# A change to a kernel

A Trainium2 kernel in raw Bass. Each change is traced through the code before it is run; then its result is given, and at the end why.

## The inputs

The reference program's inputs, by name, type and shape:

~~~text
x: float32 [2, 1024, 256]
ctx_512: float32 [2, 77, 128]
g_xattn: float32 [2]
g_ffn: float32 [2]
L0_xattn_Wq: float32 [256, 256]
L0_xattn_bq: float32 [256]
L0_xattn_Wk: float32 [128, 256]
L0_xattn_bk: float32 [256]
L0_xattn_Wv: float32 [128, 256]
L0_xattn_bv: float32 [256]
L0_ffn_w1: float32 [256, 1024]
L0_ffn_b1: float32 [1024]
L0_ffn_w2: float32 [1024, 256]
L0_ffn_b2: float32 [256]
L1_xattn_Wq: float32 [256, 256]
L1_xattn_bq: float32 [256]
L1_xattn_Wk: float32 [128, 256]
L1_xattn_bk: float32 [256]
L1_xattn_Wv: float32 [128, 256]
L1_xattn_bv: float32 [256]
L1_xattn_Wo: float32 [256, 256]
L1_xattn_bo: float32 [256]
L1_ffn_wg: float32 [256, 8]
L1_ffn_w1: float32 [8, 256, 1024]
L1_ffn_b1: float32 [8, 1024]
L1_ffn_w2: float32 [8, 1024, 256]
L1_ffn_b2: float32 [8, 256]
~~~

## The kernel

This version passes the check below. Parts that the changes do not touch are left out, as marked.

~~~python
from contextlib import ExitStack
import concourse.bass as bass
from concourse import mybir
F32 = mybir.dt.float32
F32R = mybir.dt.float32r
BF16 = mybir.dt.bfloat16
I32 = mybir.dt.int32
U32 = mybir.dt.uint32
ALU = mybir.AluOpType
ACT = mybir.ActivationFunctionType
AX_X = mybir.AxisListType.X
P = 128
GRID8 = 1.5 * 2.0 ** 15
GRID0 = 1.5 * 2.0 ** 23
STEP = 0.25
STEP_UNITS = 64
LN_EPS = 1e-5
GATE_EPS = 1e-9
ORDER = [0, 1, 2, 3, 5, 6, 7, 8, 4, 9]
ROUNDS = ([(0, c) for c in range(4)] + [(1, c) for c in range(4)]
          + [(2, 0), (2, 1), (2, 2), (3, 0), (2, 3), (3, 1), (3, 2), (3, 3), (3, 4)])
PIECES = [(0, 4), (4, 4), (8, 4), (12, 3), (15, 1)]
LAG = 3
def bcast(ap, shape):
    return ap.to_broadcast(shape)
def flamingo_gated_two_layers(nc, x, ctx_512, g_xattn, g_ffn,
                              Wq0, bq0, Wk0, bk0, Wv0, bv0, w1_0, b1_0, w2_0, b2_0,
                              Wq1, bq1, Wk1, bk1, Wv1, bv1, Wo1, bo1, wg, w1, b1, w2, b2, out):
    B, S, D = x.shape
    KEYS, CD = ctx_512.shape[1:]
    FF = w1_0.shape[1]
    NE = wg.shape[1]
    TOK = B * S
    NT = TOK // P
    NC = NT // 4
    KD = D // P
    PAIRS = FF // (2 * P)
    HEADS, HD = 16, D // 16
    HH = HEADS // KD
    HK = HH * KEYS
    KJ = -(-HK // P)
    CAP = 2 * TOK // NE
    SLOT_TILES = NE * CAP // P
    KP = KEYS + 1
    NB_PAIRS = NC * PAIRS
    RING = 2 * PAIRS
# ... lines 47 to 50 left out
    normed_rows = nc.dram_tensor("normed_rows", [TOK, D], F32).ap()
    normed_tiles = normed_rows.rearrange("(t p) d -> p t d", p=P)
    with ExitStack() as ctx:
        def sb(name, shape, dt=F32):
            return ctx.enter_context(nc.sbuf_tensor(name, shape, dt))
        def sem(name):
            return ctx.enter_context(nc.semaphore(name))
# ... lines 58 to 66 left out
        tmp = sb("tmp", [P, 8192])
        kv = sb("kv", [P, 2 * 2 * HK])
        Vblk = sb("Vblk", [P, KJ, 4, P + HH])
        wq_hi = sb("wq_hi", [P, KD, D], F32R)
        wq_lo = sb("wq_lo", [P, KD, D], F32R)
# ... lines 72 to 77 left out
        NBR = 8 + 8 * NE + 8
        biasT = sb("biasT", [P, NBR])
        ident = sb("ident", [P, P])
        tri = sb("tri", [P, P], BF16)
        ones_bf = sb("ones_bf", [P, P], BF16)
        gates = sb("gates", [P, 4])
        tg = sb("tg", [P, 4])
        minus_half = sb("minus_half", [P, 4])
        small = sb("small", [P, 32])
        st = sb("st", [P, 2, 4, 6])
        mv = sb("mv", [P, 2, 4, 2])
        ve = sb("ve", [P, 2, 4])
        rstd = sb("rstd", [P, 2, 4])
        neg_mean = small[:, 20:28].rearrange("p (s i) -> p s i", s=2)
        slot_gate = sb("slot_gate", [P, SLOT_TILES])
        src_idx = sb("src_idx", [P, SLOT_TILES], I32)
        dst_idx = sb("dst_idx", [P, SLOT_TILES], I32)
        PS = ctx.enter_context(nc.psum_tensor("PS", [P, 8, 512], F32))
        B1_0, B1, BK0, BQ0, BQ1, BK1 = 0, 8, 8 + 8 * NE, 10 + 8 * NE, 12 + 8 * NE, 14 + 8 * NE
        def view(a, *shape):
            n = 1
            for s in shape:
                n *= s
            v = tmp[:, a:a + n]
            names = " ".join(f"d{i}" for i in range(len(shape)))
            if len(shape) == 1:
                return v
            return v.rearrange(f"p ({names}) -> p {names}", **{f"d{i}": s for i, s in enumerate(shape)})
        at = [0]
        def take(*shape):
            n = 1
            for s in shape:
                n *= s
            v = view(at[0], *shape)
            at[0] += n
            return v
# ... lines 114 to 140 left out
        aB = view(0, 2, 2, 512)
        kB = view(2048, 2, 2, 512)
        g0B = view(4096, 2, 2, 512)
        hB = view(6144, 2, 2, 512)
        eC = view(0, 2, HEADS, KEYS)
        eT = view(2464, 2 * KJ, P)
        qT = view(5024, KD, 512)
        conc = view(6048, 2, D)
        concT = view(6560, 2, KD, P)
        yC = view(7072, 2, D)
        nmaxC = view(7584, 2, HEADS)
        recC = view(7616, 2, HEADS)
        lgT = view(7648, 512)
        Kblk = kv[:, :].rearrange("p (a b n) -> p a b n", a=2, b=2)
        r_at = [3744]
        def small_take(*shape):
            n = 1
            for d in shape:
                n *= d
            v = view(r_at[0], *shape)
            r_at[0] += n
            return v
# ... lines 163 to 195 left out
        T = PS[:, 0:2, :]
        H = PS[:, 2:6, :].rearrange("p (s f) n -> p s f n", s=2)
        O = PS[:, 6:8, :].rearrange("p b (t d) -> p (b t) d", d=D)
        ST = PS[0:KP, 2, :]
        SA = PS[:, 3, 0:4 * KEYS].rearrange("p (t n) -> p t n", t=4)
        ATA = PS[:, 2, :]
        SC = PS[:, 2:5, :]
        AT0, AT1, PV = PS[:, 5, :], PS[:, 6, :], PS[:, 7, 0:2 * (P + HH)]
        LG = PS[:, 1, 0:4 * NE].rearrange("p (t e) -> p t e", t=4)
        def score_pieces():
            return [(0, 0, 6 * KEYS, 0, 0), (0, 6 * KEYS, HK, 1, 0),
                    (1, 0, 4 * KEYS, 1, 2 * KEYS), (1, 4 * KEYS, HK, 2, 0)]
# ... lines 208 to 214 left out
        dve_chain = sem("dve_chain")
# ... lines 216 to 218 left out
        keys_placed = sem("keys_placed")
        late_split = sem("late_split")
# ... lines 221 to 229 left out
        xlo_ready = sem("xlo_ready")
# ... lines 231 to 240 left out
        pre_ready = sem("pre_ready")
        knot_ready = sem("knot_ready")
        gelu_ready = sem("gelu_ready")
        slope_ready = sem("slope_ready")
        slope_used = sem("slope_used")
        shift_ready = sem("shift_ready")
        quant_ready = sem("quant_ready")
        hhi_ready = sem("hhi_ready")
        hlo_ready = sem("hlo_ready")
        hT_used = sem("hT_used")
# ... lines 251 to 254 left out
        q_ready = sem("q_ready")
        q_copied = sem("q_copied")
        c_scores = sem("c_scores")
        c_shift = sem("c_shift")
# ... lines 259 to 289 left out
        added = sem("added")
        def round_of(stage, c):
            return ROUNDS.index((stage, c))
        NR = len(ROUNDS)
        def tiles_of(r):
            if r >= NR:
                return 0, 4
            stage, c = ROUNDS[r]
            return PIECES[c] if stage == 3 else (4 * c, 4)
        def saves_before(r):
            return sum(1 for q in range(r % 2, r, 2) if ROUNDS[q][0] == 3)
        def x_ready(eng, stage, c):
            if stage == 0:
                eng.wait_ge(x_loaded[c], 16)
            elif stage == 1:
                eng.wait_ge(x1_ready, 4 * (c + 1))
            elif stage == 2:
                eng.wait_ge(x2_ready, c + 1)
            else:
                eng.wait_ge(x3_ready, PIECES[c][0] + PIECES[c][1])
        def round_used(eng, r):
            s, c = ROUNDS[r] if r < NR else (4, 0)
            if s == 0:
                eng.wait_ge(a_columns, c + 1)
            elif s == 1:
                eng.wait_ge(hid_ready, PAIRS * (c + 1))
            elif s == 2:
                eng.wait_ge(q_ready, c + 1)
            elif s == 3:
                eng.wait_ge(lgT_ready, c + 1)
            else:
                eng.wait_ge(hid_ready, NB_PAIRS + PAIRS * (r - NR + 1))
        block = ctx.enter_context(nc.Block())
        N_FIRST, N_LATER = 9, 9
        @block.sync
        def _(sp):
            def first(dst, src):
                sp.dma_start(dst, src).then_inc(first_loaded, 16)
            def later(dst, src):
                sp.dma_start(dst, src).then_inc(setup_loaded, 16)
            def load_x(c):
                sp.dma_start(xr[:, 4 * c:4 * c + 4, :], xf[:, 4 * c:4 * c + 4, :]).then_inc(x_loaded[c], 16)
# ... lines 332 to 367 left out
            def save(d):
                r = round_of(3, d)
                i, n = tiles_of(r)
                sp.wait_ge(x3_ready, i + n)
                sp.dma_start(out_tiles[:, i:i + n, :], xr[:, i:i + n, :]).then_inc(out_init, 16)
                sp.wait_ge(xn_ready, r + 1)
                sp.dma_start(normed_tiles[:, i:i + n, :], xn[:, r % 2, 0:n, :]).then_inc(xn_saved[r % 2], 16)
# ... lines 375 to 390 left out
        def _(pool):
            def link(ins, n=[0]):
                n[0] += 1
                ins.then_inc(pool_chain, 1)
                pool.wait_ge(pool_chain, n[0])
# ... lines 396 to 415 left out
            def power(r):
                pool.wait_ge(var_ready, r + 1)
                n = tiles_of(r)[1]
                pool.tensor_tensor(rstd[:, r % 2, 0:n], ve[:, r % 2, 0:n], minus_half[:, 0:n],
                                   ALU.pow).then_inc(rstd_ready, 1)
            def low_parts(u):
                pool.wait_ge(w_hi_ready, u + 1)
                pool.tensor_tensor(w_lo[:, u % RING, :, :, :].rearrange("p a b c -> p (a b c)"),
                                   w_raw[:, u % 2, :, :, :].rearrange("p a b c -> p (a b c)"),
                                   w_hi[:, u % RING, :, :, :].rearrange("p a b c -> p (a b c)").bitcast(F32),
                                   ALU.subtract).then_inc(w_lo_ready, 1)
# ... lines 427 to 438 left out
            for g in range(NB_PAIRS + 1):
# ... lines 440 to 445 left out
                if g >= 1:
# ... lines 447 to 450 left out
                    pool.tensor_tensor(hT_lo[:, k % 4, :, :], hB[:, k % 2, :, :],
                                       hT_hi[:, k % 4, :, :].bitcast(F32), ALU.subtract).then_inc(hlo_ready, 1)
            pool.wait_ge(hT_used, NB_PAIRS)
            flag = dict(allow_small_or_imprecise_dtypes=True)
            pool.iota(iota_e, pattern=[[1, NE]], base=0, channel_multiplier=0, **flag).then_inc(rt_consts, 1)
# ... lines 456 to 476 left out
            def gather(e):
                if e == 0:
                    pool.wait_ge(idx_ready, 1)
                    for r in (NR, NR + 1):
                        pool.wait_ge(xn_saved[r % 2], 16 * saves_before(r))
                pool.wait_ge(tr_ready, NR + e - 1)
                for j in range(4):
                    a = 4 * e + j
                    pool.indirect_dma_start(xn[:, (NR + e) % 2, j, :], None, normed_rows,
                                            bass.IndirectOffsetOnAxis(ap=src_idx[:, a:a + 1].bitcast(U32), axis=0),
                                            bounds_check=TOK - 1, oob_is_err=False).then_inc(gathered[e % 2][j], 16)
            def scatter(e):
                pool.wait_ge(y_ready, e + 1)
                if e == 0:
                    pool.wait_ge(out_init, 16 * len(PIECES))
                else:
                    pool.wait_ge(added, 64 * e)
                for j in range(4):
                    a = 4 * e + j
                    pool.indirect_dma_start(out_rows,
                                            bass.IndirectOffsetOnAxis(ap=dst_idx[:, a:a + 1].bitcast(U32), axis=0),
                                            yD[:, e % 2, j, :], None, bounds_check=TOK - 1, oob_is_err=False,
                                            compute_op=ALU.add).then_inc(added, 16)
# ... lines 500 to 507 left out
        def _(act):
            def link(ins, n=[0]):
                n[0] += 1
                ins.then_inc(act_chain, 1)
                act.wait_ge(act_chain, n[0])
            def x_hi(r):
                act.wait_ge(tr_ready, r + 1)
                if r >= 2:
                    round_used(act, r - 2)
                n = P * tiles_of(r)[1]
                act.activation(xT_hi[:, r % 2, :, 0:n], T[:, :, 0:n], ACT.Copy).then_inc(xhi_ready, 1)
            def high_parts(u):
                act.wait_ge(raw_loaded[u % 2], 32 * (u // 2 + 1))
                if u >= RING:
                    v = u - RING
                    last = NB_PAIRS if v < PAIRS else NB_PAIRS + v - PAIRS + 1
                    act.wait_ge(hT_used, last)
                if u == RING - 1:
                    act.wait_ge(a_scores, NC)
                act.activation(w_hi[:, u % RING, :, :, :].rearrange("p a b c -> p (a b c)"),
                               w_raw[:, u % 2, :, :, :].rearrange("p a b c -> p (a b c)"),
                               ACT.Copy).then_inc(w_hi_ready, 1)
# ... lines 530 to 549 left out
            def add_bias(g):
                act.wait_ge(hid_ready, g + 1)
                if g == 0:
                    act.wait_ge(late_split, 1)
                    act.wait_ge(keys_placed, 4)
                    act.wait_ge(val_copied, KJ)
                if g >= 2:
                    act.wait_ge(slope_used, g - 1)
                for f in range(2):
                    col = B1_0 + 2 * (g % PAIRS) + f
                    act.activation(kB[:, g % 2, f, :], H[:, g % 2, f, :], ACT.Identity,
                                   bias=biasT[:, col:col + 1]).then_inc(pre_ready, 1)
            def apply(r):
                act.wait_ge(shift_ready, r - NC)
                act.wait_ge(tr_ready, r - 1)
                c = r - NC - 1
                if c >= 2:
                    act.wait_ge(x2_ready, c - 1)
                for i in range(4):
                    ins = act.activation(xn[:, r % 2, i, :], xr[:, 4 * ROUNDS[r][1] + i, :], ACT.Identity,
                                         scale=rstd[:, r % 2, i:i + 1], bias=neg_mean[:, r % 2, i:i + 1])
                ins.then_inc(xn_ready, 1)
            add_bias(0)
            for g in range(NB_PAIRS + 1):
                r = NC + g // PAIRS + 1
                if g < NB_PAIRS:
                    act.wait_ge(knot_ready, g + 1)
                    if g >= 2:
                        act.wait_ge(quant_ready, g - 1)
                    act.activation(g0B[:, g % 2, :, :], kB[:, g % 2, :, :], ACT.Gelu,
                                   bias=small[:, 16:17]).then_inc(gelu_ready, 1)
# ... lines 581 to 584 left out
                if g >= 1:
                    k = g - 1
                    act.wait_ge(quant_ready, k + 1)
                    if k >= 4:
                        act.wait_ge(hT_used, k - 3)
                    act.activation(hT_hi[:, k % 4, :, :], hB[:, k % 2, :, :], ACT.Copy).then_inc(hhi_ready, 1)
                if g < NB_PAIRS:
                    if g % PAIRS == 1:
# ... lines 593 to 595 left out
            def copy_queries(c):
                act.wait_ge(q_ready, c + 1)
                for m in range(KD):
                    act.activation(qT[:, m, :], T[:, m, :], ACT.Identity,
                                   bias=biasT[:, BQ1 + m:BQ1 + m + 1]).then_inc(q_copied, 1)
            def copy_logits(c):
                act.wait_ge(lgT_ready, c + 1)
                if c >= 1:
                    act.wait_ge(lg_ready, c)
                n = P * PIECES[c][1]
                act.activation(lgT[0:NE, 0:n], T[0:NE, 0, 0:n], ACT.Copy).then_inc(lgT_copied, 1)
            copy_queries(0)
            for t in range(NT + 2):
# ... lines 609 to 636 left out
                if t < NT:
                    for i, heads in enumerate((slice(0, 12), slice(12, 16))):
                        act.wait_ge(c_shift, 2 * t + 1 + i)
                        act.activation(eC[:, t % 2, heads, :], eC[:, t % 2, heads, :], ACT.Exp, scale=HD ** -0.5
                                       ).then_inc(c_exp, 1)
# ... lines 642 to 652 left out
            for G in range(NE * PAIRS):
                e, p = divmod(G, PAIRS)
                act.wait_ge(hid_ready, NB_PAIRS + G + 1)
                if G >= 2:
                    act.wait_ge(hlo_ready, NB_PAIRS + G - 1)
                for f in range(2):
                    col = B1 + 8 * e + 2 * p + f
                    act.activation(gD[:, G % 2, f, :], H[:, G % 2, f, :], ACT.Gelu,
                                   bias=biasT[:, col:col + 1]).then_inc(e_gelu, 1)
                if p == 3 and e + 1 < NE:
                    x_hi(NR + e + 1)
                u = 3 * PAIRS + G - LAG - 1
                if 3 * PAIRS <= u < (NE + 1) * PAIRS:
                    high_parts(u)
        @block.vector
        def _(dve):
            def link(ins, n=[0]):
                n[0] += 1
                ins.then_inc(dve_chain, 1)
                dve.wait_ge(dve_chain, n[0])
            def stats(r):
                stage, c = ROUNDS[r]
                x_ready(dve, stage, c)
                if r >= 2:
                    dve.wait_ge(rstd_ready, r - 1)
                first, n = tiles_of(r)
                for i in range(n):
                    ins = dve.bn_stats(st[:, r % 2, i, :], xr[:, first + i, :])
                link(ins)
                for i in range(n):
                    ins = dve.bn_aggr(mv[:, r % 2, i, :], st[:, r % 2, i, :])
                link(ins)
                dve.tensor_scalar(ve[:, r % 2, 0:n], mv[:, r % 2, 0:n, 1], LN_EPS, None,
                                  ALU.add).then_inc(var_ready, 1)
            def apply(r):
                dve.wait_ge(rstd_ready, r + 1)
                if r >= 2:
                    dve.wait_ge(tr_ready, r - 1)
                if saves_before(r):
                    dve.wait_ge(xn_saved[r % 2], 16 * saves_before(r))
                first, n = tiles_of(r)
                for i in range(n):
                    ins = dve.tensor_scalar(xn[:, r % 2, i, :], xr[:, first + i, :],
                                            mv[:, r % 2, i, 0:1], rstd[:, r % 2, i:i + 1],
                                            ALU.subtract, ALU.mult)
                ins.then_inc(xn_ready, 1)
            def x_lo(r):
                dve.wait_ge(xhi_ready, r + 1)
                n = P * tiles_of(r)[1]
                dve.tensor_tensor(xT_lo[:, r % 2, :, 0:n], T[:, :, 0:n], xT_hi[:, r % 2, :, 0:n].bitcast(F32),
                                  ALU.subtract).then_inc(xlo_ready, 1)
            link(dve.memset(small[:, 16:17], -GRID8))
            link(dve.memset(small[:, 17:18], STEP - GRID8))
# ... lines 706 to 726 left out
            def rest_of_setup():
                dve.tensor_copy(ctx_rep, bcast(ctxT.unsqueeze(2), [P, 2, HH, KEYS]))
                dve.wait_ge(setup_loaded, 16 * N_LATER)
                dve.wait_ge(setup_psum, 4)
                dve.tensor_tensor(V0[0:KEYS, :, :], PS[0:KEYS, 7, :].rearrange("p (b d) -> p b d", b=2),
                                  bcast(bv0_bc[0:KEYS, :].unsqueeze(1), [KEYS, 2, D]), ALU.add)
                for m in range(KD):
                    ins = dve.tensor_scalar(KT1[:, m, :, :], PS[:, 5, m * 2 * KEYS:(m + 1) * 2 * KEYS]
                                            .rearrange("p (b k) -> p b k", b=2),
                                            biasT[:, BK1 + m:BK1 + m + 1], None, ALU.add)
                ins.then_inc(setup_sbuf, 1)
            def value_setup(j):
                n = min(P, HK - j * P)
                if j == 0:
                    dve.wait_ge(consts_made, 6)
                dve.wait_ge(val_psum, j + 1)
                link(dve.tensor_tensor(vt[0:n], PS[0:n, 4 + j % 2, :].rearrange("p (b d) -> p b d", b=2),
                                       bcast(bv1_bc[0:n].unsqueeze(1), [n, 2, D]), ALU.add))
                m = bcast(rowmask[0:n, j, :].unsqueeze(1), [n, 4, HH])
                dve.tensor_tensor(Vblk[0:n, j, :, 0:P].rearrange("p a (h d) -> p a h d", h=HH),
                                  vt[0:n].rearrange("p b (m h d) -> p (b m) h d", m=2, h=HH),
                                  bcast(m.unsqueeze(3), [n, 4, HH, HD]), ALU.mult)
                dve.tensor_copy(Vblk[0:n, j, :, P:P + HH], m).then_inc(val_copied, 1)
                dve.wait_ge(val_copied, j + 1)
            for c in range(NC):
                dve.wait_ge(a_scores, c + 1)
                dve.tensor_reduce(nmaxA, SA, AX_X, ALU.max, negate=True).then_inc(a_max, 1)
                if c == 0:
                    rest_of_setup()
# ... lines 756 to 764 left out
                for i in range(4):
                    t = 4 * c + i
                    dve.scalar_tensor_tensor(out=xr[:, t, :], in0=O[:, i, :], scalar=recA[:, i:i + 1],
                                             in1=xr[:, t, :], op0=ALU.mult, op1=ALU.add).then_inc(x1_ready, 1)
                if c + 2 <= NC:
                    apply(c + 2)
                value_setup(c)
            dve.tensor_copy(wq_hi[:, :, :], wq1_raw)
            link(dve.tensor_copy(wg_hi[:, :, :], wg_raw[:, :, :]))
            dve.tensor_tensor(wq_lo[:, :, :], wq1_raw, wq_hi[:, :, :].bitcast(F32), ALU.subtract)
            dve.tensor_tensor(wg_lo[:, :, :], wg_raw[:, :, :], wg_hi[:, :, :].bitcast(F32),
                              ALU.subtract).then_inc(late_split, 1)
            value_setup(KJ - 1)
            dve.wait_ge(late_loaded, 48)
            def segment(g):
                a, k = aB[:, g % 2, :, :], kB[:, g % 2, :, :]
                dve.wait_ge(pre_ready, 2 * (g + 1))
                if g >= 2:
                    dve.wait_ge(quant_ready, g - 1)
                link(dve.tensor_scalar(a, k, GRID8, None, ALU.add))
                dve.tensor_scalar(k.bitcast(I32), a.bitcast(I32), -STEP_UNITS, None,
                                  ALU.bitwise_and).then_inc(knot_ready, 1)
                dve.wait_ge(knot_ready, g + 1)
                link(dve.tensor_scalar(a.bitcast(I32), a.bitcast(I32), STEP_UNITS - 1, None, ALU.bitwise_and))
            def interpolate(g):
                a = aB[:, g % 2, :, :]
                dve.wait_ge(slope_ready, g + 1)
                dve.tensor_tensor(a, a.bitcast(I32), kB[:, g % 2, :, :], ALU.mult).then_inc(slope_used, 1)
                dve.wait_ge(slope_used, g + 1)
                link(dve.scalar_tensor_tensor(out=a, in0=a, scalar=1.0 / STEP_UNITS, in1=g0B[:, g % 2, :, :],
                                              op0=ALU.mult, op1=ALU.add))
                if g >= 2:
                    dve.wait_ge(hhi_ready, g - 1)
                    dve.wait_ge(hlo_ready, g - 1)
                dve.tensor_scalar(hB[:, g % 2, :, :], a, GRID8, -GRID8, ALU.add, ALU.add).then_inc(quant_ready, 1)
            def center(r):
                dve.wait_ge(rstd_ready, r + 1)
                dve.scalar_tensor_tensor(out=neg_mean[:, r % 2, :], in0=mv[:, r % 2, :, 0], scalar=-1.0,
                                         in1=rstd[:, r % 2, :], op0=ALU.mult,
                                         op1=ALU.mult).then_inc(shift_ready, 1)
            def ffn_residual(c):
                dve.wait_ge(hT_used, PAIRS * (c + 1))
                yb = xn[:, (c + 1) % 2, :, :]
                dve.wait_ge(tr_ready, NC + c + 2)
                dve.tensor_tensor(yb, O, bcast(b2_bc[:, :].unsqueeze(1), [P, 4, D]), ALU.add).then_inc(o_free, 1)
                dve.wait_ge(o_free, c + 1)
                link(dve.tensor_scalar(yb, yb, GRID8, -GRID8, ALU.add, ALU.add))
                dve.scalar_tensor_tensor(out=xr[:, 4 * c:4 * c + 4, :], in0=yb, scalar=tg[:, 2:3],
                                         in1=xr[:, 4 * c:4 * c + 4, :], op0=ALU.mult,
                                         op1=ALU.add).then_inc(x2_ready, 1)
            for g in range(NB_PAIRS + LAG):
                r = NC + g // PAIRS + 1
                if g < NB_PAIRS:
                    segment(g)
                    if g % PAIRS == 3:
                        x_lo(r)
                if 1 <= g <= NB_PAIRS:
                    interpolate(g - 1)
                if g < NB_PAIRS:
                    if g % PAIRS == 0:
                        stats(r)
                    if g % PAIRS == 1:
                        center(r)
                if g >= LAG and (g - LAG) % PAIRS == PAIRS - 1:
                    ffn_residual((g - LAG) // PAIRS)
            def shift(t):
                dve.wait_ge(c_scores, 2 * t + 1)
                if t >= 2:
                    dve.wait_ge(c_trA, 2 * (t - 1))
                    dve.wait_ge(c_trB, t - 1)
                big = SC[:, 0:2, 0:6 * KEYS].rearrange("p b (h k) -> p b h k", k=KEYS)
                rest = SC[:, 2, 0:4 * KEYS].rearrange("p (h k) -> p h k", k=KEYS)
                mx = nmaxC[:, t % 2, :]
                dve.tensor_reduce(mx[:, 0:12].rearrange("p (b h) -> p b h", b=2), big, AX_X, ALU.max, negate=True)
                dve.wait_ge(c_scores, 2 * t + 2)
                link(dve.tensor_reduce(mx[:, 12:16], rest, AX_X, ALU.max, negate=True))
                dve.tensor_tensor(eC[:, t % 2, 0:12, :].rearrange("p (b h) k -> p b h k", b=2), big,
                                  bcast(mx[:, 0:12].rearrange("p (b h) -> p b h", b=2).unsqueeze(3),
                                        [P, 2, 6, KEYS]), ALU.add).then_inc(c_shift, 1)
                dve.tensor_tensor(eC[:, t % 2, 12:16, :], rest, bcast(mx[:, 12:16].unsqueeze(2), [P, 4, KEYS]),
                                  ALU.add).then_inc(c_shift, 1)
            def normalise(s):
                dve.wait_ge(c_pv, s + 1)
                pv = PV.rearrange("p (m n) -> p m n", m=2)
                rc = recC[:, s % 2, :].rearrange("p (m h) -> p m h", m=2)
                if s >= 2:
                    dve.wait_ge(c_ctr, s - 1)
                link(dve.reciprocal(rc, pv[:, :, P:P + HH]))
                dve.tensor_tensor(conc[:, s % 2, :].rearrange("p (m h d) -> p m h d", m=2, h=HH),
                                  pv[:, :, 0:P].rearrange("p m (h d) -> p m h d", h=HH),
                                  bcast(rc.unsqueeze(3), [P, 2, HH, HD]), ALU.mult).then_inc(c_conc, 1)
            def heads_residual(s):
                dve.wait_ge(c_wo, s + 1)
                y = yC[:, s % 2, :]
                dve.tensor_tensor(y, AT1[:, 256:512], bo_bc[:, :], ALU.add).then_inc(c_wofree, 1)
                dve.wait_ge(c_wofree, s + 1)
                dve.scalar_tensor_tensor(out=xr[:, s, :], in0=y, scalar=tg[:, 1:2], in1=xr[:, s, :],
                                         op0=ALU.mult, op1=ALU.add).then_inc(x3_ready, 1)
            def take_logits(c):
                dve.wait_ge(lg_ready, c + 1)
                first, n = PIECES[c]
                dve.tensor_copy(logits[:, first:first + n, :], LG[:, 0:n, :]).then_inc(lg_copied, 1)
# ... lines 867 to 877 left out
                if c == 0:
                    dve.wait_ge(rt_consts, 6)
                for k in range(2):
                    ins = dve.tensor_tensor(mask_bf[:, :, k, here].rearrange("p e t -> p t e"),
                                            bcast(ixf[:, k, here].unsqueeze(2), [P, n, NE]),
                                            bcast(iota_e.unsqueeze(1), [P, n, NE]), ALU.is_equal)
                return ins
            for t in range(NT + 2):
                c = t // 4
                if t < NT:
                    shift(t)
                    if t % 4 == 1 and c + 1 < NC:
                        apply(round_of(2, c + 1))
                    if t % 4 == 2 and c + 1 < NC:
                        x_lo(round_of(2, c + 1))
                    if t % 4 == 3 and c >= 1:
                        apply(round_of(3, c - 1))
                if t % 4 == 0 and c >= 2:
                    x_lo(round_of(3, c - 2))
                if 1 <= t <= NT:
# ... lines 898 to 939 left out
            def rows_hot(part):
                q = 8 * part
                dve.tensor_tensor(onehotB[:, q:q + 8, :], bcast(bl[:, q:q + 8].unsqueeze(2), [P, 8, P]),
                                  bcast(iota_b.unsqueeze(1), [P, 8, P]), ALU.is_equal).then_inc(rt_hot, 1)
# ... lines 944 to 980 left out
            def split_hidden(G):
                k = NB_PAIRS + G
                dve.wait_ge(e_gelu, 2 * (G + 1))
                dve.wait_ge(hT_used, k - 3)
                dve.tensor_copy(hT_hi[:, k % 4, :, :], gD[:, G % 2, :, :]).then_inc(hhi_ready, 1)
                dve.wait_ge(hhi_ready, k + 1)
                dve.tensor_tensor(hT_lo[:, k % 4, :, :], gD[:, G % 2, :, :],
                                  hT_hi[:, k % 4, :, :].bitcast(F32), ALU.subtract).then_inc(hlo_ready, 1)
            def low_parts(u):
                dve.wait_ge(w_hi_ready, u + 1)
                dve.tensor_tensor(w_lo[:, u % RING, :, :, :].rearrange("p a b c -> p (a b c)"),
                                  w_raw[:, u % 2, :, :, :].rearrange("p a b c -> p (a b c)"),
                                  w_hi[:, u % RING, :, :, :].rearrange("p a b c -> p (a b c)").bitcast(F32),
                                  ALU.subtract).then_inc(w_lo_ready, 1)
            def expert_out(e):
                if e == 0:
                    dve.wait_ge(b2e_loaded, 16)
                dve.wait_ge(hT_used, NB_PAIRS + PAIRS * (e + 1))
                dve.tensor_tensor(tD, O, bcast(b2e_bc[:, e, :].unsqueeze(1), [P, 4, D]),
                                  ALU.add).then_inc(o_free, 1)
# ... lines 1001 to 1024 left out
        def _(pe):
            def split_mm(o, lhs, rhs, start, stop, skip=False):
                (lh, ll), (rh, rl) = lhs, rhs
                pe.matmul(o, lh, rh, start=start, stop=False, skip_group_check=skip)
                pe.matmul(o, lh, rl, start=False, stop=False, skip_group_check=skip)
                return pe.matmul(o, ll, rh, start=False, stop=stop, skip_group_check=skip)
            def transpose_x(r):
                if r < NR:
                    pe.wait_ge(xn_ready, r + 1)
                T_free()
                turned[0] += 1
                for i in range(tiles_of(r)[1]):
                    if r >= NR:
                        e = r - NR
                        pe.wait_ge(gathered[e % 2][i], 16 * (e // 2 + 1))
                    for k in range(KD):
                        ins = pe.transpose(T[:, k, P * i:P * i + P], xn[:, r % 2, i, P * k:P * k + P], ident[:, :])
                ins.then_inc(tr_ready, 1)
            def xT(r, k, a=0, n=512):
                return xT_hi[:, r % 2, k, a:a + n], xT_lo[:, r % 2, k, a:a + n]
            turned, queries, logit_chunks, logit_rows = [0], [0], [0], [0]
            def T_free():
                if turned[0]:
                    pe.wait_ge(xlo_ready, turned[0])
                if queries[0]:
                    pe.wait_ge(q_copied, KD * queries[0])
                if logit_chunks[0]:
                    pe.wait_ge(lgT_copied, logit_chunks[0])
                if logit_rows[0]:
                    pe.wait_ge(lg_copied, logit_rows[0])
# ... lines 1055 to 1064 left out
            ins.then_inc(setup_psum, 1)
            def keys(bank, w):
                for m in range(KD):
                    ins = pe.matmul(PS[:, bank, m * 2 * KEYS:(m + 1) * 2 * KEYS], w[:, P * m:P * m + P],
                                    ctxT.rearrange("p b k -> p (b k)"), start=True, stop=True)
                return ins
# ... lines 1071 to 1082 left out
            def values(j):
                n = min(P, HK - j * P)
                if j >= 2:
                    pe.wait_ge(val_copied, j - 1)
                for b in range(2):
                    rows = ctx_rep[:, b, :, :].rearrange("p h k -> p (h k)")[:, P * j:P * j + n]
                    ins = pe.matmul(PS[0:n, 4 + j % 2, D * b:D * b + D], rows, wv1_sb, start=True, stop=True)
                ins.then_inc(val_psum, 1)
            pe.wait_ge(setup_sbuf, 3)
            for c in range(NC):
                b = c // (NC // 2)
                pe.wait_ge(xlo_ready, c + 1)
                if c >= 1:
                    pe.wait_ge(a_trcopied, c)
# ... lines 1097 to 1127 left out
            def unit_of(g):
                return g % PAIRS if g < NB_PAIRS else g - NB_PAIRS + PAIRS
            def hidden(g):
                r = NC + g // PAIRS if g < NB_PAIRS else NR + (g - NB_PAIRS) // PAIRS
                u = unit_of(g)
                pe.wait_ge(xlo_ready, r + 1)
                pe.wait_ge(w_lo_ready, u + 1)
                if 2 <= g < NB_PAIRS:
                    pe.wait_ge(pre_ready, 2 * (g - 1))
                elif g == 0:
                    pe.wait_ge(a_trcopied, NC)
                elif g == 1:
                    pe.wait_ge(val_copied, KJ)
                elif g >= NB_PAIRS + 2:
                    pe.wait_ge(e_gelu, 2 * (g - NB_PAIRS - 1))
                for f in range(2):
                    for k in range(KD):
                        w = [a[:, u % RING, 0, k, P * f:P * f + P] for a in (w_hi, w_lo)]
                        ins = split_mm(H[:, g % 2, f, :], w, xT(r, k), k == 0, k == KD - 1)
                ins.then_inc(hid_ready, 1)
            def project(g):
                u = unit_of(g)
                n, p = divmod(g, PAIRS)
                pe.wait_ge(hlo_ready, g + 1)
                if p == 0 and n > 0:
                    pe.wait_ge(o_free, n)
                elif p == 0:
                    pe.wait_ge(x1_ready, NT)
                for f in range(2):
                    for i in range(4):
                        h = [a[:, g % 4, f, P * i:P * i + P] for a in (hT_hi, hT_lo)]
                        w = [a[:, u % RING, 1, f, :] for a in (w_hi, w_lo)]
                        first = p == 0 and f == 0 and i % 2 == 0
                        last = p == PAIRS - 1 and f == 1 and i % 2 == 1
                        ins = split_mm(O[:, i, :], h, w, first, last, skip=True)
                ins.then_inc(hT_used, 1)
            for g in range(NB_PAIRS + LAG):
                if g < NB_PAIRS:
                    hidden(g)
                    if g % PAIRS == 3:
                        transpose_x(NC + g // PAIRS + 1)
                if g >= LAG:
                    project(g - LAG)
            pe.wait_ge(keys_placed, 4)
            pe.wait_ge(late_split, 1)
            pe.wait_ge(late_loaded, 48)
            def logits_columns(c):
                r = round_of(3, c)
                pe.wait_ge(xlo_ready, r + 1)
                T_free()
                n = P * PIECES[c][1]
                for k in range(KD):
                    ins = split_mm(T[0:NE, 0, 0:n], (wg_hi[:, k, :], wg_lo[:, k, :]), xT(r, k, 0, n),
                                   k == 0, k == KD - 1)
                ins.then_inc(lgT_ready, 1)
                logit_chunks[0] += 1
            def logits_rows(c):
                pe.wait_ge(lgT_copied, c + 1)
                for i in range(PIECES[c][1]):
                    ins = pe.transpose(LG[:, i, :], lgT[0:NE, P * i:P * i + P], ident[0:NE, 0:NE])
                ins.then_inc(lg_ready, 1)
                logit_rows[0] += 1
            def turn_heads(s):
                pe.wait_ge(c_conc, s + 1)
                pe.wait_ge(c_copB, min(s + 2, NT))
                if s >= 1:
                    pe.wait_ge(c_wofree, s)
                for k in range(KD):
                    ins = pe.transpose(AT1[:, P * k:P * k + P], conc[:, s % 2, P * k:P * k + P], ident[:, :])
                ins.then_inc(c_ctr, 1)
            def queries_of(c):
                pe.wait_ge(xlo_ready, round_of(2, c) + 1)
                T_free()
                for m in range(KD):
                    for k in range(KD):
                        w = [a[:, k, P * m:P * m + P] for a in (wq_hi, wq_lo)]
                        ins = split_mm(T[:, m, :], w, xT(round_of(2, c), k), k == 0, k == KD - 1)
                ins.then_inc(q_ready, 1)
                queries[0] += 1
            def scores(t, pieces):
                b = t // (NT // 2)
                for m, a, z, bank, col in pieces:
                    ins = pe.matmul(SC[:, bank, col:col + z - a], qT[:, m, P * (t % 4):P * (t % 4) + P],
                                    Kblk[:, m, b, a:z], start=True, stop=True)
                return ins
            def turn(s, q, dst):
                m, j = divmod(ORDER[q], KJ)
                n = min(P, HK - j * P)
                e = eC[:, s % 2, :, :].rearrange("p h k -> p (h k)")
                return pe.transpose(dst[0:n, :], e[:, m * HK + j * P:m * HK + j * P + n], ident[:, :])
            queries_of(0)
            pe.wait_ge(pre_ready, 2 * NB_PAIRS)
            pe.wait_ge(o_free, NC)
            for t in range(NT + 2):
                c = t // 4
                s = t - 1
                if 1 <= t <= NT:
                    pe.wait_ge(c_exp, 2 * s + 1)
                    if s >= 1:
                        pe.wait_ge(c_copA, 2 * s)
                    for q in range(4):
                        ins = turn(s, q, AT0[:, P * q:P * q + P])
                    ins.then_inc(c_trA, 1)
                if t < NT:
                    pe.wait_ge(q_copied, KD * (c + 1))
                    if t >= 1:
                        pe.wait_ge(c_shift, 2 * t)
                    scores(t, score_pieces()[0:2])
                if 1 <= t <= NT:
                    pe.wait_ge(c_exp, 2 * s + 2)
                    if s >= 2:
                        pe.wait_ge(c_wofree, s - 1)
                    for q in range(4):
                        ins = turn(s, 4 + q, AT1[:, P * q:P * q + P])
                    ins.then_inc(c_trB, 1)
                    pe.wait_ge(c_copA, 2 * s + 1)
# ... lines 1244 to 1246 left out
                if t < NT:
                    scores(t, score_pieces()[2:3]).then_inc(c_scores, 1)
                    scores(t, score_pieces()[3:4]).then_inc(c_scores, 1)
                    if t % 4 == 2 and c + 1 < NC:
                        transpose_x(round_of(2, c + 1))
# ... lines 1252 to 1292 left out
            pe.matmul(PS[:, 5, 0:256], tri[:, :], marks, start=True, stop=True)
            pe.matmul(PS[:, 5, 256:512], ones_bf[:, :], marks, start=True, stop=True).then_inc(rt_rank, 1)
            pe.wait_ge(rt_sel, 2)
            for q in range(32):
# ... lines 1297 to 1300 left out
            def gates_of_slots():
                pe.wait_ge(rt_hot, 5)
                T_free()
                for q in range(32):
                    ins = pe.matmul(T[:, 0, 0:96], onehotB[:, q, :],
                                    sel_gate[:, q, :, :].rearrange("p a n -> p (a n)"),
                                    start=(q == 0), stop=(q == 31))
                ins.then_inc(rt_slots, 1)
# ... lines 1309 to 1320 left out
_INS = ["x", "ctx_512", "g_xattn", "g_ffn",
# ... lines 1322 to 1326 left out
def kernel(**inputs):
# ... lines 1328 to 1332 left out
    for name in _INS:
        a = np.ascontiguousarray(inputs[name])
        arrays[f"in_{name}"] = a
        args.append(nc.dram_tensor(f"in_{name}", a.shape, mybir.dt.from_np(a.dtype), kind="ExternalInput").ap())
    out = nc.dram_tensor("out", inputs["x"].shape, F32, kind="ExternalOutput").ap()
# ... lines 1338 to 1341 left out
~~~

## The check

Each version is built for the chip and then run in the instruction-level simulator with its race detector on. The run must end, and the outputs must be finite and agree with the reference within bounds. A version can fail by a data race, a semaphore race, a deadlock, NaN or inf, wrong values, a read of memory that it has not written, or a refusal by the build. The simulator fills memory that was never written with NaN and refuses most reads of bytes that still belong to an earlier tile.

## Change 1, to the kernel above

~~~diff
--- before.py
+++ after.py
@@ -84,6 +84,7 @@
         tg = sb("tg", [P, 4])
         minus_half = sb("minus_half", [P, 4])
         small = sb("small", [P, 32])
+        nmaxC = sb("nmaxC", [P, 2, HEADS])
         st = sb("st", [P, 2, 4, 6])
         mv = sb("mv", [P, 2, 4, 2])
         ve = sb("ve", [P, 2, 4])
@@ -148,7 +149,6 @@
         conc = view(6048, 2, D)
         concT = view(6560, 2, KD, P)
         yC = view(7072, 2, D)
-        nmaxC = view(7584, 2, HEADS)
         recC = view(7616, 2, HEADS)
         lgT = view(7648, 512)
         Kblk = kv[:, :].rearrange("p (a b n) -> p a b n", a=2, b=2)
@@ -666,10 +666,13 @@
                     high_parts(u)
         @block.vector
         def _(dve):
-            def link(ins, n=[0]):
-                n[0] += 1
+            marks = [0]
+            def mark(ins):
+                marks[0] += 1
                 ins.then_inc(dve_chain, 1)
-                dve.wait_ge(dve_chain, n[0])
+                return marks[0]
+            def link(ins):
+                dve.wait_ge(dve_chain, mark(ins))
             def stats(r):
                 stage, c = ROUNDS[r]
                 x_ready(dve, stage, c)
@@ -776,27 +779,34 @@
                               ALU.subtract).then_inc(late_split, 1)
             value_setup(KJ - 1)
             dve.wait_ge(late_loaded, 48)
-            def segment(g):
-                a, k = aB[:, g % 2, :, :], kB[:, g % 2, :, :]
-                dve.wait_ge(pre_ready, 2 * (g + 1))
-                if g >= 2:
-                    dve.wait_ge(quant_ready, g - 1)
-                link(dve.tensor_scalar(a, k, GRID8, None, ALU.add))
-                dve.tensor_scalar(k.bitcast(I32), a.bitcast(I32), -STEP_UNITS, None,
-                                  ALU.bitwise_and).then_inc(knot_ready, 1)
-                dve.wait_ge(knot_ready, g + 1)
-                link(dve.tensor_scalar(a.bitcast(I32), a.bitcast(I32), STEP_UNITS - 1, None, ALU.bitwise_and))
-            def interpolate(g):
-                a = aB[:, g % 2, :, :]
-                dve.wait_ge(slope_ready, g + 1)
-                dve.tensor_tensor(a, a.bitcast(I32), kB[:, g % 2, :, :], ALU.mult).then_inc(slope_used, 1)
-                dve.wait_ge(slope_used, g + 1)
-                link(dve.scalar_tensor_tensor(out=a, in0=a, scalar=1.0 / STEP_UNITS, in1=g0B[:, g % 2, :, :],
-                                              op0=ALU.mult, op1=ALU.add))
-                if g >= 2:
-                    dve.wait_ge(hhi_ready, g - 1)
-                    dve.wait_ge(hlo_ready, g - 1)
-                dve.tensor_scalar(hB[:, g % 2, :, :], a, GRID8, -GRID8, ALU.add, ALU.add).then_inc(quant_ready, 1)
+            def pair_step(g):
+                if g < NB_PAIRS:
+                    a, k = aB[:, g % 2, :, :], kB[:, g % 2, :, :]
+                    dve.wait_ge(pre_ready, 2 * (g + 1))
+                    if g >= 2:
+                        dve.wait_ge(quant_ready, g - 1)
+                    link(dve.tensor_scalar(a, k, GRID8, None, ALU.add))
+                    dve.tensor_scalar(k.bitcast(I32), a.bitcast(I32), -STEP_UNITS, None,
+                                      ALU.bitwise_and).then_inc(knot_ready, 1)
+                p = g - 1
+                if p >= 0:
+                    v = aB[:, p % 2, :, :]
+                    dve.wait_ge(slope_ready, p + 1)
+                    dve.tensor_tensor(v, v.bitcast(I32), kB[:, p % 2, :, :], ALU.mult).then_inc(slope_used, 1)
+                if g < NB_PAIRS:
+                    dve.wait_ge(knot_ready, g + 1)
+                    offset = mark(dve.tensor_scalar(a.bitcast(I32), a.bitcast(I32), STEP_UNITS - 1, None,
+                                                    ALU.bitwise_and))
+                if p >= 0:
+                    dve.wait_ge(slope_used, p + 1)
+                    link(dve.scalar_tensor_tensor(out=v, in0=v, scalar=1.0 / STEP_UNITS, in1=g0B[:, p % 2, :, :],
+                                                  op0=ALU.mult, op1=ALU.add))
+                    if p >= 2:
+                        dve.wait_ge(hhi_ready, p - 1)
+                        dve.wait_ge(hlo_ready, p - 1)
+                    dve.tensor_scalar(hB[:, p % 2, :, :], v, GRID8, -GRID8, ALU.add, ALU.add).then_inc(quant_ready, 1)
+                elif g < NB_PAIRS:
+                    dve.wait_ge(dve_chain, offset)
             def center(r):
                 dve.wait_ge(rstd_ready, r + 1)
                 dve.scalar_tensor_tensor(out=neg_mean[:, r % 2, :], in0=mv[:, r % 2, :, 0], scalar=-1.0,
@@ -812,21 +822,6 @@
                 dve.scalar_tensor_tensor(out=xr[:, 4 * c:4 * c + 4, :], in0=yb, scalar=tg[:, 2:3],
                                          in1=xr[:, 4 * c:4 * c + 4, :], op0=ALU.mult,
                                          op1=ALU.add).then_inc(x2_ready, 1)
-            for g in range(NB_PAIRS + LAG):
-                r = NC + g // PAIRS + 1
-                if g < NB_PAIRS:
-                    segment(g)
-                    if g % PAIRS == 3:
-                        x_lo(r)
-                if 1 <= g <= NB_PAIRS:
-                    interpolate(g - 1)
-                if g < NB_PAIRS:
-                    if g % PAIRS == 0:
-                        stats(r)
-                    if g % PAIRS == 1:
-                        center(r)
-                if g >= LAG and (g - LAG) % PAIRS == PAIRS - 1:
-                    ffn_residual((g - LAG) // PAIRS)
             def shift(t):
                 dve.wait_ge(c_scores, 2 * t + 1)
                 if t >= 2:
@@ -843,6 +838,21 @@
                                         [P, 2, 6, KEYS]), ALU.add).then_inc(c_shift, 1)
                 dve.tensor_tensor(eC[:, t % 2, 12:16, :], rest, bcast(mx[:, 12:16].unsqueeze(2), [P, 4, KEYS]),
                                   ALU.add).then_inc(c_shift, 1)
+            for g in range(NB_PAIRS + LAG):
+                r = NC + g // PAIRS + 1
+                if g <= NB_PAIRS:
+                    pair_step(g)
+                if g == NB_PAIRS + 2:
+                    shift(0)
+                if g < NB_PAIRS:
+                    if g % PAIRS == 3:
+                        x_lo(r)
+                    if g % PAIRS == 0:
+                        stats(r)
+                    if g % PAIRS == 1:
+                        center(r)
+                if g >= LAG and (g - LAG) % PAIRS == PAIRS - 1:
+                    ffn_residual((g - LAG) // PAIRS)
             def normalise(s):
                 dve.wait_ge(c_pv, s + 1)
                 pv = PV.rearrange("p (m n) -> p m n", m=2)
@@ -884,8 +894,9 @@
                 return ins
             for t in range(NT + 2):
                 c = t // 4
+                if 1 <= t < NT:
+                    shift(t)
                 if t < NT:
-                    shift(t)
                     if t % 4 == 1 and c + 1 < NC:
                         apply(round_of(2, c + 1))
                     if t % 4 == 2 and c + 1 < NC:
@@ -1161,15 +1172,37 @@
                         last = p == PAIRS - 1 and f == 1 and i % 2 == 1
                         ins = split_mm(O[:, i, :], h, w, first, last, skip=True)
                 ins.then_inc(hT_used, 1)
+            def queries_of(c):
+                pe.wait_ge(xlo_ready, round_of(2, c) + 1)
+                T_free()
+                for m in range(KD):
+                    for k in range(KD):
+                        w = [a[:, k, P * m:P * m + P] for a in (wq_hi, wq_lo)]
+                        ins = split_mm(T[:, m, :], w, xT(round_of(2, c), k), k == 0, k == KD - 1)
+                ins.then_inc(q_ready, 1)
+                queries[0] += 1
+            def scores(t, pieces):
+                b = t // (NT // 2)
+                for m, a, z, bank, col in pieces:
+                    ins = pe.matmul(SC[:, bank, col:col + z - a], qT[:, m, P * (t % 4):P * (t % 4) + P],
+                                    Kblk[:, m, b, a:z], start=True, stop=True)
+                return ins
             for g in range(NB_PAIRS + LAG):
+                if g == NB_PAIRS:
+                    pe.wait_ge(late_split, 1)
+                    queries_of(0)
+                if g == NB_PAIRS + 2:
+                    pe.wait_ge(keys_placed, 4)
+                    pe.wait_ge(q_copied, KD)
+                    pe.wait_ge(pre_ready, 2 * NB_PAIRS)
+                    scores(0, score_pieces()[0:3]).then_inc(c_scores, 1)
+                    scores(0, score_pieces()[3:4]).then_inc(c_scores, 1)
                 if g < NB_PAIRS:
                     hidden(g)
                     if g % PAIRS == 3:
                         transpose_x(NC + g // PAIRS + 1)
                 if g >= LAG:
                     project(g - LAG)
-            pe.wait_ge(keys_placed, 4)
-            pe.wait_ge(late_split, 1)
             pe.wait_ge(late_loaded, 48)
             def logits_columns(c):
                 r = round_of(3, c)
@@ -1195,30 +1228,13 @@
                 for k in range(KD):
                     ins = pe.transpose(AT1[:, P * k:P * k + P], conc[:, s % 2, P * k:P * k + P], ident[:, :])
                 ins.then_inc(c_ctr, 1)
-            def queries_of(c):
-                pe.wait_ge(xlo_ready, round_of(2, c) + 1)
-                T_free()
-                for m in range(KD):
-                    for k in range(KD):
-                        w = [a[:, k, P * m:P * m + P] for a in (wq_hi, wq_lo)]
-                        ins = split_mm(T[:, m, :], w, xT(round_of(2, c), k), k == 0, k == KD - 1)
-                ins.then_inc(q_ready, 1)
-                queries[0] += 1
-            def scores(t, pieces):
-                b = t // (NT // 2)
-                for m, a, z, bank, col in pieces:
-                    ins = pe.matmul(SC[:, bank, col:col + z - a], qT[:, m, P * (t % 4):P * (t % 4) + P],
-                                    Kblk[:, m, b, a:z], start=True, stop=True)
-                return ins
             def turn(s, q, dst):
                 m, j = divmod(ORDER[q], KJ)
                 n = min(P, HK - j * P)
                 e = eC[:, s % 2, :, :].rearrange("p h k -> p (h k)")
                 return pe.transpose(dst[0:n, :], e[:, m * HK + j * P:m * HK + j * P + n], ident[:, :])
-            queries_of(0)
-            pe.wait_ge(pre_ready, 2 * NB_PAIRS)
             pe.wait_ge(o_free, NC)
-            for t in range(NT + 2):
+            for t in range(1, NT + 2):
                 c = t // 4
                 s = t - 1
                 if 1 <= t <= NT:
@@ -1230,8 +1246,7 @@
                     ins.then_inc(c_trA, 1)
                 if t < NT:
                     pe.wait_ge(q_copied, KD * (c + 1))
-                    if t >= 1:
-                        pe.wait_ge(c_shift, 2 * t)
+                    pe.wait_ge(c_shift, 2 * t)
                     scores(t, score_pieces()[0:2])
                 if 1 <= t <= NT:
                     pe.wait_ge(c_exp, 2 * s + 2)
~~~

### Trace

1. Hunks in order.
 - `nmaxC` becomes its own SBUF tensor `[P, 2, HEADS]` (128 B per partition); its view at tmp 7584 goes.
 - DVE `link` is split into `mark` and `link`, on `dve_chain`, with a counter list `marks`.
 - `segment` and `interpolate` become `pair_step` (aB, kB, g0B, hB; `knot_ready`, `slope_used`, `quant_ready`).
 - The DVE loop moves below `shift`, calls `pair_step`, puts `x_lo` after the interpolation, and calls `shift(0)` at `g == NB_PAIRS + 2`. The later loop shifts only t >= 1.
 - PE moves `queries_of` and `scores` up: `queries_of(0)` at g = NB_PAIRS, tile 0's scores at NB_PAIRS + 2, with the `keys_placed`, `late_split`, `q_copied` and `pre_ready` waits. Its head loop starts at t = 1.

2. Numbers. eC ends at 2464 = 2·16·KEYS, so KEYS = 77. qT is 5024..6048, so KD = 2 and D = 256. PAIRS = 4 agrees with `p == 3 and e + 1 < NE` in the expert loop, and `ROUNDS` gives NC = 4. Hence NB_PAIRS = 16 and RING = 8; the queries issue at g = 16 and the scores at g = 18.

3. `pair_step(0)`: ADD writes aB[0] and is linked; the AND writes kB[0] and raises `knot_ready` to 1. There is no p. DVE waits for `knot_ready` 1, the offset AND gets a mark, and the `elif` waits on that mark. So aB[0] is complete before step 1 multiplies it.

4. `pair_step(1)`: a = aB[1], v = aB[0], distinct slots. The multiply waits for `slope_ready` 1. Offset 1 is marked but not waited on directly. Is it complete before step 2's multiply reads aB[1]? The `link` on the `scalar_tensor_tensor` comes after the mark, so its wait value is one higher on a counter that only DVE increments. Reaching it includes offset 1.

5. Middle trip g = 9, p = 8. ADD overwrites aB[1], last read by the hB operation of p = 7; `dve.wait_ge(quant_ready, g - 1)` asks for 8, which is that operation. The offset's overwrite of `a` waits for `knot_ready` 10, so the knot operation has read it. hB[0] is rewritten after `hhi_ready` 7 and `hlo_ready` 7, the readers of k = 6. These are the old conditions.

6. Last trip g = 16, p = 15: only the p part runs, and `quant_ready` reaches 16. `a` and `offset` are not touched, since both uses lie under `g < NB_PAIRS`.

7. Could the merged order deadlock? `pair_step(g)` raises `knot_ready` before waiting for `slope_ready` g. That comes from ACT and Pool work on pair g - 1, whose knot was released one step earlier. `x_lo(8)` at g = 15 now follows the interpolation of 14, which needs `slope_ready` 15 and `hhi_ready`/`hlo_ready` 13, none of which follow from `xlo_ready` 9. Only `queries_of(0)` needs that value there. No cycle in the printed lines.

8. `queries_of(0)` at PE g = 16 writes T, banks 0 and 1. The last T user is `transpose_x(8)` at g = 15. `T_free` waits for `xlo_ready` = turned = 9, and DVE's `x_lo(8)` waits for `xhi_ready` 9, so both readers are finished. xT slot 0 holds round 8 = (2, 0), and `late_split` covers wq_hi and wq_lo. The `late_loaded` wait used to precede this call. Can a late load be missed? DVE passes `dve.wait_ge(late_loaded, 48)` before any `x_lo` of this loop, so `xlo_ready` 9 carries the order.

9. `copy_queries(0)` writes qT at 5024..6048, over g0B (4096..6144). Formerly `q_ready` 1 came after `project(15)`; now it does not. Is g0B still being read? ACT calls it after its own loop, whose trip g = 16 has k = 15 and runs `act.wait_ge(quant_ready, k + 1)`, that is 16. That increment follows the linked `scalar_tensor_tensor`, DVE's last read of g0B. Any slope reader of g0B lies before `slope_ready` 16, which DVE also waited for. qT ends below hB at 6144, so hB's late readers are clear of it.

10. Scores at g = 18 write SC, banks 2 to 4, where H (banks 2 to 5) lay. `hidden(14)` used 2 and 3, `hidden(15)` used 4 and 5. `pre_ready` 32 means every `add_bias` read has completed. qT is covered by `q_copied` KD, Kblk by `keys_placed` 4. Pieces 0 to 2 give one increment and piece 3 the second, so c_scores reaches 2 as before. Two pieces share bank 3 with start set; the PSUM page of the Trainium skill says this clears bits and not data, and neither piece accumulates.

11. `shift(0)` reads banks 2 and 3 after c_scores 1 while piece 3 writes bank 4, a different bank. Bank 4 is read after c_scores 2. `project(15)` writes O, banks 6 and 7, meanwhile: no shared bank.

12. `shift(0)` writes eC[0] at 0..1232, over aB[0] and part of aB[1]. DVE's hB operation of p = 15 reads aB[1], and DVE has no explicit wait for `quant_ready` 16. The Trainium skill's DVE page warns that same-engine order without a semaphore is unsafe for read-after-write. Here a semaphore stands between: `link(dve.tensor_reduce(mx[:, 12:16], ...))` comes after the hB operation on the same queue, which the PSUM page calls strict FIFO for VectorE, and DVE waits for its completion before writing eC. The same form, one increment on the last of several operations, closes `bn_stats` in `stats`. The write is ordered.

13. The reduces write nmaxC before that wait. At 7584 it would lie in hB[1] (7168..8192), which ACT and Pool may still be reading for k = 15. The new tensor is separate, and both halves of slot 0 are written before `bcast(mx...)` reads them, under the link. Growth is 128 B.

14. Progress at the tail. PE at g = 18 waits for `q_copied` 2 before `project(15)`. ACT reaches `copy_queries(0)` after k = 15, which needs `hT_used` 12, from `project(11)` at PE g = 14, and quant 16. DVE's `shift(0)` needs c_scores only, then `ffn_residual(3)` needs `hT_used` 16, from `project(15)` directly after the scores. If an ACT left-out line waits for `hT_used` 16, it comes after `copy_queries(0)`, and PE does not need it. No cycle.

15. The removed t = 0 trip on PE: its printed work was the scores only. `pe.wait_ge(o_free, NC)` still precedes t = 1, whose transposes write banks 5 and 6, and `c_shift` 2 guards SC there. Lines 1252 to 1292 are left out; anything at t = 0 there cannot be seen.

16. Does the new list `marks` in DVE hide a name? PE uses a `marks` operand of 256 columns whose definition is left out. No printed DVE line uses it as a tensor; the left-out ones cannot be judged.

17. Forecast: every wait that moved has a printed replacement. The riskiest new access is `shift(0)` writing eC over aB before the last projection, closed by the linked reduce, with qT over g0B next, closed by ACT's wait for `quant_ready` 16. The remaining doubt is in unseen lines and the shadowed name. A pass is expected.

Verdict before the run: it passes the check (chance of passing: 85 in 100).

### Result

The version passed the check.

## Why change 1 passed

A near version failed with a data race:

~~~text
RaceCondition: Single-core race (core 0)
WRITE(tmp) without proper synchronization with prior op READ(tmp) which is Pool instruction #66, but this WRITE is only synchronized with Pool instructions through #65.
Prior Instruction I-370 :  PL TensorTensor wait:S[hT_used]>=12 out=[dt.float32r@hT_lo_set+3072:[[4096, 128], [1, 1024]]] in=[dt.float32@tmp_set+7168:[[8192, 128], [1, 1024]], dt.float32@hT_hi_set+3072:[[4096, 128], [1, 1024]]] op=AluOpType.subtract  update:S[hlo_ready]++1
[cut]
~~~

From that version to this one:

~~~diff
--- before.py
+++ after.py
@@ -85,4 +85,5 @@
         minus_half = sb("minus_half", [P, 4])
         small = sb("small", [P, 32])
+        nmaxC = sb("nmaxC", [P, 2, HEADS])
         st = sb("st", [P, 2, 4, 6])
         mv = sb("mv", [P, 2, 4, 2])
@@ -149,5 +150,4 @@
         concT = view(6560, 2, KD, P)
         yC = view(7072, 2, D)
-        nmaxC = view(7584, 2, HEADS)
         recC = view(7616, 2, HEADS)
         lgT = view(7648, 512)
~~~

The riskiest place is `shift(0)`, which now runs before `ffn_residual(3)` and its wait for `hT_used` 16. Its maxima went to tmp 7584..7600, inside `hB[1]` (7168..8192). The added line `nmaxC = sb("nmaxC", [P, 2, HEADS])` gives them bytes of their own.

The near version shows what that prevents. Pool #66 reads `tmp_set+7168`, 1024 wide, writes `hT_lo_set+3072` (slot 3) and waits for `hT_used` 12: the subtraction for k = 15. The message does not print the writer; it is likely the first `tensor_reduce` of `shift(0)`. Before it, DVE waited for `hlo_ready` 14 at p = 15, while k = 15 raises 16, and `c_scores` 1 no longer carries that value.

In the kernel before the change, `project(15)` waited for `hlo_ready` 16 ahead of the scores, so `c_scores` ordered the read. DVE also passed `hT_used` 16 in `ffn_residual(3)`.

The other early writes hold by code. `eC[0]` (0..1232) over `aB` follows the link on the second reduce; `qT` over `g0B` follows ACT's wait for `quant_ready` 16. The deciding rule is from the code and the message: an engine's write to shared bytes needs a wait or an explicit drain that covers every earlier reader.

On a chip. No chip run of this version is shown, and a pass in the simulator leaves that open.

The trace in hindsight. The forecast was right. Step 13 decided it: nmaxC at 7584 would lie in `hB[1]`, and the new tensor removes the overlap; the near version's message bears this out for Pool.

Step 13 is false in "which ACT and Pool may still be reading": only Pool may. ACT's k = 15 copy precedes `copy_queries(0)` on its queue, which the PSUM page calls strict FIFO for ScalarE; `q_copied` 2 then precedes `scores(0)`, and `c_scores` 1 precedes the reduce.

Step 14 guessed about an unseen ACT wait for `hT_used` 16; the result shows no hang. Step 15 left open unseen work at t = 0, and step 16 the name `marks`; the pass shows no failure from either.

To carry over. When a stage is moved ahead of the last reader of an overlaid scratch region, check every byte range the stage writes, the small statistics included, against readers on other engines whose completion the old position carried.
